# A change to a kernel

A Trainium2 kernel in raw Bass. Each change is traced through the code before it is run; then its result is given, and at the end why.

## The inputs

From the reference program:

~~~python
kernel_name = 'mk_adj_resnorm_d2_adj_r2_2051e1'
_drawn_inputs = setup_inputs
def setup_inputs(seed: int=0):
    np.random.seed(seed)
    _w = jnp.asarray
    def _rec_inputs():
        import jax
        import jax.numpy as jnp
        _gk = jax.random.key(seed)
        x = -0.000929 + 1 * jax.random.normal(jax.random.fold_in(_gk, 1), (8192, 64), jnp.float32)
        _a = jax.random.bernoulli(jax.random.fold_in(_gk, 2), 0.000976562, (8192, 8192))
        _a = jnp.logical_or(_a, jnp.swapaxes(_a, -1, -2))
        _a = jnp.logical_or(_a, jnp.eye(8192, dtype=bool))
        _af = _a.astype(jnp.float32)
        _af = _af * jax.random.uniform(jax.random.fold_in(_gk, 3), (8192, 8192), jnp.float32, 0.05, 0.0423436)
        adj = _af
        return (x, adj)
    x, adj = _rec_inputs()
    def _L0_gnn_setup():
        import jax, jax.numpy as jnp
        import numpy as np
        N, F_IN, F_OUT, K = (8192, 64, 64, 3)
        key = jax.random.key(seed)
        k1, k2, k3, k4 = jax.random.split(key, 4)
        x = jax.random.normal(k1, (N, F_IN), dtype=jnp.float32)
        L_tilde = jax.random.normal(k2, (N, N), dtype=jnp.float32) / np.float32(np.sqrt(N))
        stdv = 1.0 / np.sqrt(F_OUT)
        weights = jax.random.uniform(k3, (K + 1, F_IN, F_OUT), dtype=jnp.float32, minval=-stdv, maxval=stdv)
        bias = jax.random.uniform(k4, (F_OUT,), dtype=jnp.float32, minval=-stdv, maxval=stdv)
        return {'x': x, 'L_tilde': L_tilde, 'weights': weights, 'bias': bias}
    _L0_gnn_all = _L0_gnn_setup()
    _L0_gnn_in = {k: v for k, v in _L0_gnn_all.items() if k in ('weights', 'bias')}
    del _L0_gnn_all
    def _L1_gnn_setup():
        import jax, jax.numpy as jnp
        import numpy as np
        N = 5000
        DIM = 64
        F_CONST = 1.0
        B_CONST = 0.1
        R_CONST = 0.01
        key = jax.random.key(seed)
        k1, k2 = jax.random.split(key)
        t = jnp.zeros((1,), dtype=jnp.float32)
        x = jax.random.uniform(k1, (N, DIM), dtype=jnp.float32)
        A = jax.random.uniform(k2, (N, N), dtype=jnp.float32)
        return {'t': t, 'x': x, 'A': A}
    _L1_gnn_all = _L1_gnn_setup()
    _L1_gnn_in = {k: v for k, v in _L1_gnn_all.items() if k in ('t',)}
    del _L1_gnn_all
    return {'x': x, 'adj': adj, 'L0_gnn_weights': _L0_gnn_in['weights'], 'L0_gnn_bias': _L0_gnn_in['bias'], 'L1_gnn_t': _L1_gnn_in['t']}
def setup_inputs(seed=0):
    import zlib
    import numpy as np
    out = dict(_drawn_inputs(seed))
    spreads = {}
    factors = {}
    for name, (base, spread) in spreads.items():
        noise = np.random.default_rng([zlib.crc32(name.encode()), seed]).standard_normal(out[name].shape)
        drawn = base * np.exp(spread * noise) if base else spread * noise
        out[name] = jnp.asarray(drawn.astype(out[name].dtype))
    for name, factor in factors.items():
        out[name] = (out[name] * factor).astype(out[name].dtype)
    return out
~~~

## The kernel

This version passes the check below. Lines that stand in the diff are not repeated here, as marked.

~~~python
from contextlib import ExitStack
import concourse.bass as bass
from concourse import mybir
P = 128
ALU = mybir.AluOpType
F32 = mybir.dt.float32
F32R = mybir.dt.float32r
ACT = mybir.ActivationFunctionType
AX_X = mybir.AxisListType.X
SLOTS = 4
CUT = (0, 6, 8, 9)
TURN, USE = 2, (4, 4, 6, 7)
EPS = 1e-5
F_CONST, B_CONST, R_CONST = 1.0, 0.1, 0.01
# ... lines 15 to 20 stand in the diff
        self.diagonal = sweep in DIAGONAL
        latest = max(0, (n if isinstance(n, int) else CUT[sweep]) - 1)
        use = USE[before[0]] if before else 0
        self.turn_at, self.use_at = min(TURN, latest), min(use, latest)
        self.work_at = tuple(min(k, latest) for k in range(4, use))
def rows(eng, nb):
    yield Row(DOWN, 0, nb - 1, None)
    with eng.Fori(1, nb) as r:
        yield Row(DOWN, r, nb - 1, (DOWN, r - 1))
    before = (DOWN, nb - 1)
    for n in range(CUT[UP2]):
        yield Row(UP2, nb - 1 - n, n, before)
        before = (UP2, nb - 1 - n)
    with eng.Fori(CUT[UP2], nb) as n:
        yield Row(UP2, (nb - 1) - n, n, (UP2, nb - n))
    before = (UP2, 0)
    for n in range(CUT[DOWN3]):
        yield Row(DOWN3, n, n, before)
        before = (DOWN3, n)
    with eng.Fori(CUT[DOWN3], nb - 1) as n:
        yield Row(DOWN3, n, n, (DOWN3, n - 1))
    yield Row(DOWN3, nb - 1, nb - 1, (DOWN3, nb - 2))
    yield Row(LAST, 0, nb - 1, (DOWN3, nb - 1))
    with eng.Fori(1, nb - CUT[LAST]) as r:
        yield Row(LAST, r, (nb - 1) - r, (LAST, r - 1))
    for n in range(CUT[LAST] - 1, -1, -1):
        yield Row(LAST, nb - 1 - n, n, (LAST, nb - 2 - n))
def blocks(eng, row):
    first = max(2, row.use_at + 1)
    if isinstance(row.n, int) and row.n <= first:
        yield from range(max(1, row.n))
        return
    yield from range(first)
    with eng.Fori(first, row.n) as k:
        yield k
def at(k, position):
    return isinstance(k, int) and k == position
def column(row, k, nb):
    if row.sweep == DOWN:
        return (row.r + 1 + k) % nb
    if row.sweep == UP2:
        return (nb - 1) - k
    if row.sweep == DOWN3:
        return k
    return row.r + 1 + k
class Count:
    def __init__(self, eng, name, top, start=0):
        self.eng, self.top = eng, top
        self.reg = eng.alloc_register(name)
        eng.reg_mov(self.reg, start)
    def value(self):
        return self.eng.snap(self.reg, min_val=0, max_val=self.top)
    def add(self, by=1):
        self.eng.reg_add(self.reg, self.reg, by)
def chebyshev_program(nc: bass.Bass, a_blocks, x_rows, x_cols, weights, bias, out):
    nb, _, _, _, wide = a_blocks.shape
    tiles = wide // P
    half = tiles // 2
# ... lines 79 to 84 stand in the diff
            return ctx.enter_context(nc.sbuf_tensor(name, shape, dtype))
        def psum(name, shape):
            return ctx.enter_context(nc.psum_tensor(name, shape, F32))
        def sem(name):
            return ctx.enter_context(nc.semaphore(name))
        a_ring = sb("a_ring", [P, SLOTS, tiles * wide])
        a_diag = sb("a_diag", [P, 2, tiles * wide])
        a_high = sb("a_high", [P, 2, tiles * wide], F32R)
# ... lines 93 to 102 stand in the diff
        sq = sb("sq", [P, tiles, feat])
        stat = sb("stat", [P, 2, tiles])
        eps = sb("eps", [P, 1])
        acc = psum("acc", [P, 2, wide])
        turned = psum("turned", [P, tiles, P])
        s_x = [sem(f"s_x{c}") for c in range(4)]
        s_const = sem("s_const")
        s_ident = sem("s_ident")
        s_opinit = sem("s_opinit")
        s_slot = [sem(f"s_slot{i}") for i in range(SLOTS)]
        s_landed = sem("s_landed")
        s_diag = sem("s_diag")
        s_high = sem("s_high")
        s_low = sem("s_low")
        s_high_d = sem("s_high_d")
        s_low_d = sem("s_low_d")
# ... lines 119 to 124 stand in the diff
        s_result = sem("s_result")
        s_bank = sem("s_bank")
        s_var = sem("s_var")
        s_std = sem("s_std")
        s_out = sem("s_out")
        def staging(sweep, col, t):
            if sweep == LAST:
                return (staged[:, t, 0].rearrange("p (a f) -> p a f", a=2),
                        operand[:, col, t, :, NOW[LAST], :])
            return (staged[:, t].rearrange("p a f -> p (a f)"),
                    operand[:, col, t].rearrange("p a s f -> p (a s f)"))
        block = ctx.enter_context(nc.Block())
        @block.sync
# ... lines 138 to 143 stand in the diff
            def step(sweep):
                if sweep == DOWN:
                    sp.reg_add(col_at, col_at, 1)
                    sp.reg_alu(col_at, col_at, nb, op=ALU.mod)
                    sp.reg_alu(edge, col_at, row_at, op=ALU.is_equal)
                    sp.reg_add(row_at, row_at, edge)
                    sp.reg_add(col_at, col_at, edge)
                    sp.reg_add(col_at, col_at, edge)
                    sp.reg_alu(col_at, col_at, nb, op=ALU.mod)
                elif sweep == UP2:
                    sp.reg_alu(col_at, col_at, 1, op=ALU.subtract)
                    sp.reg_alu(edge, col_at, row_at, op=ALU.is_equal)
                    sp.reg_alu(row_at, row_at, edge, op=ALU.subtract)
                    sp.reg_alu(row_at, row_at, 0, op=ALU.max)
                    sp.reg_alu(edge, edge, nb, op=ALU.mult)
                    sp.reg_alu(col_at, col_at, edge, op=ALU.max)
                    sp.reg_alu(col_at, col_at, nb - 1, op=ALU.min)
                elif sweep == DOWN3:
                    sp.reg_add(col_at, col_at, 1)
                    sp.reg_alu(edge, col_at, row_at, op=ALU.is_equal)
                    sp.reg_add(row_at, row_at, edge)
                    sp.reg_alu(edge, edge, -nb, op=ALU.mult)
                    sp.reg_add(col_at, col_at, edge)
                    sp.reg_alu(col_at, col_at, 0, op=ALU.max)
                else:
                    sp.reg_add(col_at, col_at, 1)
                    sp.reg_alu(edge, col_at, nb, op=ALU.is_equal)
                    sp.reg_add(row_at, row_at, edge)
                    sp.reg_alu(col_at, col_at, nb, op=ALU.mod)
                    sp.reg_alu(edge, edge, row_at, op=ALU.mult)
# ... lines 174 to 187 stand in the diff
                    sp.dma_start(a_ring[:, s, :],
# ... lines 189 to 195 stand in the diff
                quad(DOWN)
            triangle = off_diagonal // 2 // SLOTS
# ... lines 198 to 205 stand in the diff
            sp.wait_ge(s_out, 16 * nb)
        @block.scalar
        def _(act):
            def load_diagonal(r, place):
                act.dma_start(a_diag[:, place, :], a_blocks[r, r].rearrange("p t i -> p (t i)")
                              ).then_inc(s_diag, 16)
            for c in range(4):
                part = slice(c * nb // 4, (c + 1) * nb // 4)
                act.dma_start(natural[:, part], x_rows[:, part]).then_inc(s_x[c], 16)
            act.dma_start(cols[feat:P], x_cols.rearrange("f (b i) -> f b i", i=wide)).then_inc(s_const, 16)
            load_diagonal(0, 0)
            act.dma_start(bias_all[:, :], bias.rearrange("(a f) -> a f", a=1).broadcast_to([P, feat])
                          ).then_inc(s_const, 16)
            act.wait_ge(s_ident, 5)
            act.dma_start(turn_w[0:feat, 0, 0:feat], weights[1]).then_inc(s_const, 16)
            act.dma_start(turn_w[feat:P, 0, 0:feat], weights[0]).then_inc(s_const, 16)
            act.dma_start(turn_w[0:feat, 2, 0:feat], weights[3]).then_inc(s_const, 16)
            act.dma_start(turn_w[feat:P, 2, 0:feat], weights[2]).then_inc(s_const, 16)
# ... lines 224 to 240 stand in the diff
                        act.wait_ge(*ready())
                    part = slice(g * half * wide, (g + 1) * half * wide)
                    act.activation(high[:, part], source[:, part], ACT.Copy).then_inc(done, 1)
                if handled[0] >= 2:
                    freed.add(tiles)
            def stage(sweep):
                col = act.snap(col_at, min_val=0, max_val=nb - 1)
                for t in range(half):
                    if handled[0] >= 1:
                        act.wait_ge(s_tile, tile_freed.value() + (t + 1))
                    place, source = staging(sweep, col, t)
                    act.activation(place, source, ACT.Copy).then_inc(s_staged_a, 1)
                if handled[0] >= 1:
# ... lines 254 to 265 stand in the diff
                act.activation(stat[:, 1, :], stat[:, 1, :], ACT.Sqrt, scale=1.0 / feat, bias=eps[:, 0:1]
                               ).then_inc(s_std, 1)
            for row in rows(act, nb):
                for k in blocks(act, row):
                    if at(k, row.use_at) and row.before:
# ... lines 271 to 290 stand in the diff
                    slot_no.add()
                    act.reg_alu(slot_no.reg, slot_no.reg, SLOTS, op=ALU.mod)
                if row.before and row.before[0] == LAST:
# ... lines 294 to 308 stand in the diff
            act.dma_start(out[nb - 1], natural[:, nb - 1]).then_inc(s_out, 16)
        @block.gpsimd
# ... lines 311 to 316 stand in the diff
                for side in sides:
                    rows_of_side = slice(side * feat, (side + 1) * feat)
                    nc.gpsimd.affine_select(out=turn_w[rows_of_side, kind, feat:P],
                                            in_=turn_w[rows_of_side, kind, feat:P],
                                            compare_op=ALU.not_equal, fill=1.0, base=0,
                                            pattern=[[-1, feat]], channel_multiplier=1).then_inc(s_ident, 1)
            closed = Count(pool, "closed", many)
            tile_freed = Count(pool, "tile_freed", many)
            col_at = pool.alloc_register("col_at")
            handled = [0]
            pool.wait_ge(s_ident, 5)
            pool.wait_ge(s_opinit, 1)
            def wait_for_result():
                pool.wait_ge(s_result, closed.value())
            def stage(sweep):
                col = pool.snap(col_at, min_val=0, max_val=nb - 1)
# ... lines 333 to 339 stand in the diff
                handled[0] += 1
# ... lines 341 to 356 stand in the diff
                    pool.reg_mov(col_at, row.r)
                    if at(row.n, 0) and row.before:
                        wait_for_result()
                    stage(row.sweep)
# ... lines 361 to 368 stand in the diff
                x = total.value()
                high, low = a_high[:, x % 2, :], a_low[:, x % 2, :]
# ... lines 371 to 390 stand in the diff
                    last = nc.tensor.matmul(turned[:, t, :], turn_in[:, t * P:(t + 1) * P],
                                            turn_w[:, sweep, :], start=True, stop=True)
                last.then_inc(s_turned, 1)
            for row in rows(pe, nb):
                number = row_no.value()
                bank, bank_before = number % 2, (number + 1) % 2
                if row.before:
                    pe.wait_ge(s_bank, banks.value())
                    banks.add()
                for k in blocks(pe, row):
# ... lines 401 to 415 stand in the diff
        def _(dve):
            nc.vector.memset(operand[:, :, :, :, 1, :].bitcast(F32), 0.0)
            for c in range(4):
                part = slice(c * nb // 4, (c + 1) * nb // 4)
                dve.wait_ge(s_x[c], 16)
                nc.vector.tensor_copy(operand[:, part, :, 0, 0, :], natural[:, part])
                dve.drain()
                last = nc.vector.tensor_tensor(operand[:, part, :, 1, 0, :], natural[:, part],
                                               operand[:, part, :, 0, 0, :], ALU.subtract)
            last.then_inc(s_opinit, 1)
            dve.sem_inc(s_bank, 1)
            total = Count(dve, "total", many)
            ring = Count(dve, "ring", many)
# ... lines 429 to 446 stand in the diff
                dve.drain()
                nc.vector.scalar_tensor_tensor(out=h[:], in0=mean.unsqueeze(2).broadcast_to([P, tiles, feat]),
                                               scalar=-1.0 / feat, in1=h[:], op0=ALU.mult, op1=ALU.add)
                dve.drain()
            def square():
                nc.vector.tensor_tensor(sq[:], h[:], h[:], ALU.mult)
                dve.drain()
                nc.vector.tensor_reduce(out=stat[:, 1, :], in_=sq[:], op=ALU.add, axis=AX_X
                                        ).then_inc(s_var, 1)
                norms.add()
            def normalise(r):
                dve.wait_ge(s_std, norms.value())
                nc.vector.reciprocal(stat[:, 0, :], stat[:, 1, :])
                dve.drain()
                return nc.vector.tensor_tensor(natural[:, r], h[:],
                                               stat[:, 0, :].unsqueeze(2).broadcast_to([P, tiles, feat]),
                                               ALU.mult)
            def gather_result(sweep, r, bank):
                now = NOW[sweep]
                mine, other = halves[now], halves[1 - now]
                if sweep in DIAGONAL:
                    nc.vector.tensor_copy(turn_in[other], cols[other, r])
                if sweep == DOWN:
                    nc.vector.tensor_copy(turn_in[mine], acc[mine, bank]).then_inc(s_turnin, 1)
                elif sweep == LAST:
                    nc.vector.tensor_copy(turn_in[other], acc[other, bank])
                    nc.vector.tensor_tensor(turn_in[mine], acc[mine, bank], cols[mine, r], ALU.add
                                            ).then_inc(s_turnin, 1)
                else:
                    nc.vector.scalar_tensor_tensor(out=turn_in[mine], in0=acc[mine, bank], scalar=2.0,
                                                   in1=cols[mine, r], op0=ALU.mult, op1=ALU.add
                                                   ).then_inc(s_turnin, 1)
            def store_operand(r, side, value):
                nc.vector.tensor_copy(operand[:, r, :, 0, side, :], value)
                dve.drain()
                return nc.vector.tensor_tensor(operand[:, r, :, 1, side, :], value,
                                               operand[:, r, :, 0, side, :], ALU.subtract)
            def work_on(step, sweep, r, number):
                by_rows, share = turned[:, :, feat:P], turned[:, :, 0:feat]
                if step == 0:
                    dve.wait_ge(s_turned, number)
                if sweep == DOWN3:
                    if step == 0:
                        nc.vector.tensor_tensor(h[:], natural[:, r], share, ALU.add)
                        dve.drain()
                        center()
                    elif step == 1:
                        square()
                elif sweep == LAST:
                    outer = stat[:, 0, :]
                    if step == 0:
                        nc.vector.tensor_tensor(sq[:], natural[:, r], by_rows, ALU.mult)
                        nc.vector.tensor_scalar(h[:], natural[:, r], -B_CONST, F_CONST, ALU.mult, ALU.add)
                        dve.drain()
                        nc.vector.tensor_reduce(out=outer, in_=sq[:], op=ALU.add, axis=AX_X)
                        dve.drain()
                    elif step == 1:
                        nc.vector.scalar_tensor_tensor(
                            out=h[:], in0=outer.unsqueeze(2).broadcast_to([P, tiles, feat]),
                            scalar=-R_CONST, in1=h[:], op0=ALU.mult, op1=ALU.add)
                        dve.drain()
                        nc.vector.tensor_tensor(h[:], h[:], natural[:, r], ALU.add)
                        dve.drain()
                    else:
                        center()
                        square()
            def store_result(sweep, r, number):
                side = 1 - NOW[sweep]
                by_rows, share = turned[:, :, feat:P], turned[:, :, 0:feat]
                if sweep in (DOWN, UP2):
                    dve.wait_ge(s_turned, number)
                    store_operand(r, side, by_rows).then_inc(s_result, 1)
                    if sweep == DOWN:
                        nc.vector.tensor_tensor(natural[:, r], natural[:, r], share, ALU.add)
                        dve.drain()
                        nc.vector.tensor_tensor(natural[:, r], natural[:, r],
                                                bias_all[:].unsqueeze(1).broadcast_to([P, tiles, feat]), ALU.add)
                elif sweep == DOWN3:
                    normalise(r)
                    dve.drain()
                    store_operand(r, side, natural[:, r]).then_inc(s_result, 1)
                else:
                    normalise(r).then_inc(s_result, 1)
            def keep_sums(sweep, r, bank):
                now = NOW[sweep]
                mine, other = halves[now], halves[1 - now]
                if sweep in (DOWN, UP2):
                    nc.vector.scalar_tensor_tensor(out=cols[other, r], in0=acc[other, bank], scalar=2.0,
                                                   in1=cols[other, r], op0=ALU.mult, op1=ALU.subtract)
                    nc.vector.tensor_copy(cols[mine, r], turn_in[mine]).then_inc(s_bank, 1)
                elif sweep == DOWN3:
                    nc.vector.tensor_copy(cols[other, r], acc[other, bank]).then_inc(s_bank, 1)
                else:
                    dve.sem_inc(s_bank, 1)
            for row in rows(dve, nb):
# ... lines 542 to 548 stand in the diff
                        dve.drain()
                        if sweep in (UP2, LAST) and at(before, nb - 1):
                            dve.wait_ge(s_zeroed, 1)
                        else:
                            dve.wait_ge(s_tile, blocks_before * tiles)
                        if sweep == DOWN:
                            dve.wait_ge(s_const, 6 * 16)
                        gather_result(sweep, before, bank_before)
                    for step, position in enumerate(row.work_at):
                        if at(k, position):
                            work_on(step, *row.before, number)
                    if at(k, row.use_at) and row.before:
# ... lines 561 to 585 stand in the diff
            dve.wait_ge(s_zeroed, 2)
            gather_result(LAST, nb - 1, (4 * nb + 1) % 2)
            for step in range(3):
                work_on(step, LAST, nb - 1, 4 * nb)
            store_result(LAST, nb - 1, 4 * nb)
def kernel(x, adj, L0_gnn_weights, L0_gnn_bias, L1_gnn_t):
    import numpy as np
    import concourse.bacc as bacc
    from concourse.bass_utils import run_bass_kernel_spmd
    n, feat = x.shape
    wide = 512
    nb, tiles = n // wide, wide // P
    adj, x = np.asarray(adj), np.asarray(x)
    a_blocks = np.ascontiguousarray(
        adj.reshape(nb, wide, nb, tiles, P).transpose(0, 2, 4, 3, 1))
    x_rows = np.ascontiguousarray(x.reshape(nb, tiles, P, feat).transpose(2, 0, 1, 3))
    arrays = {"a_blocks": a_blocks, "x_rows": x_rows, "x_cols": np.ascontiguousarray(x.T),
              "weights": np.ascontiguousarray(L0_gnn_weights), "bias": np.ascontiguousarray(L0_gnn_bias)}
    nc = bacc.Bacc("TRN2", target_bir_lowering=False, num_devices=1)
    args = [nc.dram_tensor(k, v.shape, F32, kind="ExternalInput").ap() for k, v in arrays.items()]
    out = nc.dram_tensor("out", (nb, P, tiles, feat), F32, kind="ExternalOutput").ap()
    chebyshev_program(nc, *args, out)
    result = run_bass_kernel_spmd(nc, [arrays], core_ids=[0])
    got = result.results[0]["out"]
    return np.ascontiguousarray(got.transpose(0, 2, 1, 3).reshape(n, feat))
~~~

## The check

Each version is built for the chip and then run in the instruction-level simulator with its race detector on. The run must end, and the outputs must be finite and agree with the reference within bounds. A version can fail by a data race, a semaphore race, a deadlock, NaN or inf, wrong values, a read of memory that it has not written, or a refusal by the build. The simulator fills memory that was never written with NaN and refuses most reads of bytes that still belong to an earlier tile.

## Change 1, to the kernel above

~~~diff
--- before.py
+++ after.py
@@ -15,6 +15,7 @@
 DOWN, UP2, DOWN3, LAST = range(4)
 NOW = (0, 1, 0, 1)
 DIAGONAL = (DOWN, DOWN3)
+SPLIT_HALVES = (2, 2, 2, 1)
 class Row:
     def __init__(self, sweep, r, n, before):
         self.sweep, self.r, self.n, self.before = sweep, r, n, before
@@ -79,6 +80,7 @@
     feat = x_cols.shape[0]
     off_diagonal = nb * (nb - 1)
     assert feat == 64 and wide == 512 and (off_diagonal // 2) % SLOTS == 0
+    before_last = off_diagonal * 2 + 2 * nb
     many = 4 * nb * nb * tiles
     with ExitStack() as ctx:
         def sb(name, shape, dtype=F32):
@@ -93,10 +95,12 @@
         a_low = sb("a_low", [P, 2, tiles * wide], F32R)
         operand = sb("operand", [P, nb, tiles, 2, 2, feat], F32R)
         staged = sb("staged", [P, tiles, 2, 2 * feat], F32R)
+        staged_again = sb("staged_again", [P, tiles, 2, feat])
+        staged_last = sb("staged_last", [P, half, 2, feat])
         cols = sb("cols", [P, nb, wide])
         natural = sb("natural", [P, nb, tiles, feat])
         turn_in = sb("turn_in", [P, wide])
-        zero = sb("zero", [P, wide])
+        zero = sb("zero", [P, P])
         bias_all = sb("bias_all", [P, feat])
         turn_w = sb("turn_w", [P, 4, P])
         h = sb("h", [P, tiles, feat])
@@ -119,6 +123,8 @@
         s_staged_a = sem("s_staged_a")
         s_staged_p = sem("s_staged_p")
         s_tile = sem("s_tile")
+        s_again_in = sem("s_again_in")
+        s_again = sem("s_again")
         s_zeroed = sem("s_zeroed")
         s_turnin = sem("s_turnin")
         s_turned = sem("s_turned")
@@ -138,6 +144,7 @@
         def _(sp):
             quads = Count(sp, "quads", many)
             former = Count(sp, "former", many)
+            former_last = Count(sp, "former_last", many)
             row_at, col_at, edge = (sp.alloc_register(name) for name in ("row_at", "col_at", "edge"))
             sp.reg_mov(row_at, 0)
             sp.reg_mov(col_at, 1)
@@ -174,14 +181,16 @@
                     sp.reg_add(col_at, col_at, edge)
                     sp.reg_alu(edge, edge, 1, op=ALU.min)
                     sp.reg_add(col_at, col_at, edge)
-            def quad(sweep, first=False):
-                q, f = quads.value(), former.value()
+            def quad(sweep, first=False, by_tensor=False):
+                q, f = quads.value(), (former_last if by_tensor else former).value()
                 for s in range(SLOTS):
                     if not first or s == SLOTS - 1:
                         oldest = (s + 1) % SLOTS
                         sp.wait_ge(s_slot[oldest], 16 * (q if oldest else q + 1))
                         sp.sem_inc(s_landed, 1)
-                    if not first:
+                    if by_tensor:
+                        sp.wait_ge(s_tile, f * (SLOTS * tiles) + (before_last + (s + 1)) * tiles)
+                    elif not first:
                         sp.wait_ge(s_low, f * (SLOTS * 2) + (s + 1) * 2)
                     r = sp.snap(row_at, min_val=0, max_val=nb - 1)
                     c = sp.snap(col_at, min_val=0, max_val=nb - 1)
@@ -189,7 +198,9 @@
                                  a_blocks[r, c].rearrange("p t i -> p (t i)")).then_inc(s_slot[s], 16)
                     step(sweep)
                 quads.add()
-                if not first:
+                if by_tensor:
+                    former_last.add()
+                elif not first:
                     former.add()
             quad(DOWN, first=True)
             with sp.Fori(1, off_diagonal // SLOTS) as _q:
@@ -198,8 +209,13 @@
             for sweep, start in ((UP2, (nb - 2, nb - 1)), (DOWN3, (1, 0)), (LAST, (0, 1))):
                 sp.reg_mov(row_at, start[0])
                 sp.reg_mov(col_at, start[1])
-                with sp.Fori(0, triangle) as _q:
+                if sweep != LAST:
+                    with sp.Fori(0, triangle) as _q:
+                        quad(sweep)
+                else:
                     quad(sweep)
+                    with sp.Fori(1, triangle) as _q:
+                        quad(sweep, by_tensor=True)
             for s in range(1, SLOTS):
                 sp.wait_ge(s_slot[s], 16 * (off_diagonal // SLOTS + 3 * triangle))
                 sp.sem_inc(s_landed, 1)
@@ -224,17 +240,17 @@
             total = Count(act, "total", many)
             ring = Count(act, "ring", many)
             slot_no = Count(act, "slot_no", SLOTS - 1)
-            diag = Count(act, "diag", many)
             loads = Count(act, "loads", many)
+            agains = Count(act, "agains", many)
             closed = Count(act, "closed", many)
             norms = Count(act, "norms", many)
             freed = Count(act, "freed", many)
             tile_freed = Count(act, "tile_freed", many)
             col_at = act.alloc_register("col_at")
             handled = [0]
-            def round_block(source, ready, done):
+            def round_block(sweep, source, ready, done):
                 high = a_high[:, total.value() % 2, :]
-                for g in range(2):
+                for g in range(SPLIT_HALVES[sweep]):
                     if handled[0] >= 2:
                         act.wait_ge(s_tile, freed.value() + (g + 1) * half)
                     if g == 0:
@@ -254,12 +270,6 @@
                     tile_freed.add(tiles)
                 total.add()
                 handled[0] += 1
-            def diagonal_block(first):
-                if first:
-                    loads.add()
-                place = (loads.value() + 1) % 2
-                round_block(a_diag[:, place, :], lambda: (s_diag, 16 * loads.value()), s_high_d)
-                diag.add()
             def deviation():
                 norms.add()
                 act.wait_ge(s_var, norms.value())
@@ -271,20 +281,22 @@
                         sweep, before = row.before
                         if sweep in (DOWN3, LAST):
                             deviation()
-                        if sweep in DIAGONAL:
-                            diagonal_block(first=False)
-                            act.reg_mov(col_at, before)
                         closed.add()
+                        if sweep == DOWN:
+                            act.wait_ge(s_turned, closed.value())
+                            act.activation(staged_again[:, :, 1, :], turned[:, :, feat:P], ACT.Copy
+                                           ).then_inc(s_again_in, 1)
                         if sweep != LAST:
                             act.wait_ge(s_result, closed.value())
-                        if sweep in DIAGONAL:
-                            stage(sweep)
+                        if sweep == DOWN3:
+                            act.activation(staged_again[:, :, 1, :], natural[:, before], ACT.Copy
+                                           ).then_inc(s_again_in, 1)
                     if at(row.n, 0):
                         break
                     if handled[0] == 0:
                         act.wait_ge(s_opinit, 1)
                     slot = slot_no.value()
-                    round_block(a_ring[:, slot, :], lambda: (s_landed, ring.value() + 1), s_high)
+                    round_block(row.sweep, a_ring[:, slot, :], lambda: (s_landed, ring.value() + 1), s_high)
                     act.reg_mov(col_at, column(row, k, nb))
                     stage(row.sweep)
                     ring.add()
@@ -294,15 +306,21 @@
                     act.wait_ge(s_result, closed.value())
                     act.dma_start(out[row.before[1]], natural[:, row.before[1]]).then_inc(s_out, 16)
                 if row.diagonal:
-                    split_before = diag.value()
-                    diagonal_block(first=True)
+                    place = loads.value() % 2
+                    loads.add()
+                    count = loads.value()
+                    round_block(row.sweep, a_diag[:, place, :], lambda: (s_diag, count * 16), s_high_d)
                     act.reg_mov(col_at, row.r)
                     stage(row.sweep)
                     if not (row.sweep == DOWN3 and at(row.r, nb - 1)):
                         act.reg_mov(col_at, (row.r + 1) % nb)
-                        if row.before:
-                            act.wait_ge(s_low_d, split_before * 2)
-                        load_diagonal(act.snap(col_at, min_val=0, max_val=nb - 1), loads.value() % 2)
+                        if row.before and row.before[0] in DIAGONAL:
+                            agains.add()
+                            act.wait_ge(s_again, agains.value())
+                        elif row.before:
+                            agains.add()
+                            act.wait_ge(s_again, nb)
+                        load_diagonal(act.snap(col_at, min_val=0, max_val=nb - 1), count % 2)
             deviation()
             closed.add()
             act.wait_ge(s_result, closed.value())
@@ -311,6 +329,8 @@
         def _(pool):
             nc.gpsimd.memset(zero[:], 0.0)
             nc.gpsimd.memset(eps[:], EPS)
+            nc.gpsimd.memset(staged_again[:], 0.0)
+            nc.gpsimd.memset(staged_last[:], 0.0)
             nc.gpsimd.memset(turn_w[:], 0.0).then_inc(s_ident, 1)
             pool.wait_ge(s_ident, 1)
             for kind, sides in ((DOWN, (0,)), (UP2, (1,)), (LAST, (0, 1))):
@@ -333,7 +353,10 @@
                 for t in range(half, tiles):
                     if handled[0] >= 1:
                         pool.wait_ge(s_tile, tile_freed.value() + (t + 1))
-                    place, source = staging(sweep, col, t)
+                    if sweep == LAST:
+                        place, source = staged_last[:, t - half, 1, :], natural[:, col, t, :]
+                    else:
+                        place, source = staging(sweep, col, t)
                     nc.gpsimd.tensor_copy(place, source).then_inc(s_staged_p, 1)
                 if handled[0] >= 1:
                     tile_freed.add(tiles)
@@ -341,16 +364,11 @@
             for row in rows(pool, nb):
                 for k in blocks(pool, row):
                     if at(k, row.use_at) and row.before:
-                        sweep, before = row.before
                         closed.add()
-                        if sweep in DIAGONAL:
-                            pool.reg_mov(col_at, before)
-                            wait_for_result()
-                            stage(sweep)
                     if at(row.n, 0):
                         break
                     pool.reg_mov(col_at, column(row, k, nb))
-                    if at(k, row.use_at) and row.before and row.before[0] not in DIAGONAL:
+                    if at(k, row.use_at) and row.before and row.before[0] != LAST:
                         wait_for_result()
                     stage(row.sweep)
                 if row.diagonal:
@@ -361,8 +379,10 @@
         @block.tensor
         def _(pe):
             total = Count(pe, "total", many)
+            slot_no = Count(pe, "slot_no", SLOTS - 1)
             ring = Count(pe, "ring", many)
             diag = Count(pe, "diag", many)
+            agains = Count(pe, "agains", many)
             row_no = Count(pe, "row_no", many)
             banks = Count(pe, "banks", many, start=1)
             def multiply(sweep, bank, start, on_diagonal=False):
@@ -371,20 +391,38 @@
                 count, split = (diag, s_low_d) if on_diagonal else (ring, s_low)
                 y = count.value()
                 for t in range(tiles):
-                    if t % half == 0:
-                        pe.wait_ge(split, y * 2 + (t // half + 1))
+                    g = t // half
+                    if t % half == 0 and g < SPLIT_HALVES[sweep]:
+                        pe.wait_ge(split, y + (g + 1))
                     pe.wait_ge(s_staged_a if t < half else s_staged_p, x * half + (t % half + 1))
                     part = slice(t * wide, (t + 1) * wide)
-                    nc.tensor.matmul(acc[:, bank, :], staged[:, t, 0, :], high[:, part],
-                                     start=start and t == 0, stop=False, skip_group_check=True)
-                    last = nc.tensor.matmul(acc[:, bank, :], staged[:, t, 0, :], low[:, part],
-                                            start=False, stop=False, skip_group_check=True)
-                    if sweep != LAST:
-                        last = nc.tensor.matmul(acc[:, bank, :], staged[:, t, 1, :], high[:, part],
-                                                start=False, stop=False, skip_group_check=True)
+                    if g < SPLIT_HALVES[sweep]:
+                        passes = [(staged[:, t, 0, :], high[:, part]), (staged[:, t, 0, :], low[:, part]),
+                                  (staged[:, t, 1, :], high[:, part])]
+                        if sweep == LAST:
+                            passes.pop()
+                    else:
+                        passes = [(staged_last[:, t - half].rearrange("p s f -> p (s f)"),
+                                   a_ring[:, slot_no.value(), part])]
+                    for n, (stationary, moving) in enumerate(passes):
+                        last = nc.tensor.matmul(acc[:, bank, :], stationary, moving,
+                                                start=start and t == n == 0, stop=False,
+                                                skip_group_check=True)
                     last.then_inc(s_tile, 1)
                 total.add()
-                count.add()
+                count.add(SPLIT_HALVES[sweep])
+                if not on_diagonal:
+                    slot_no.add()
+                    pe.reg_alu(slot_no.reg, slot_no.reg, SLOTS, op=ALU.mod)
+            def multiply_again(bank):
+                place = agains.value() % 2
+                agains.add()
+                pe.wait_ge(s_again_in, agains.value())
+                for t in range(tiles):
+                    last = nc.tensor.matmul(acc[:, bank, :], staged_again[:, t].rearrange("p s f -> p (s f)"),
+                                            a_diag[:, place, t * wide:(t + 1) * wide],
+                                            start=False, stop=False, skip_group_check=True)
+                last.then_inc(s_again, 1)
             def turn(sweep, number):
                 pe.wait_ge(s_turnin, number)
                 for t in range(tiles):
@@ -401,15 +439,17 @@
                     if at(k, row.turn_at) and row.before:
                         turn(row.before[0], number)
                     if at(k, row.use_at) and row.before and row.before[0] in DIAGONAL:
-                        multiply(row.before[0], bank_before, False, on_diagonal=True)
+                        multiply_again(bank_before)
                     if at(row.n, 0):
                         break
                     multiply(row.sweep, bank, at(k, 0))
                 if row.diagonal:
                     multiply(row.sweep, bank, at(row.n, 0), on_diagonal=True)
                 elif at(row.n, 0):
-                    nc.tensor.matmul(acc[:, bank, :], zero[:, 0:P], zero[:, :], start=True, stop=False,
-                                     skip_group_check=True).then_inc(s_zeroed, 1)
+                    for t in range(tiles):
+                        last = nc.tensor.matmul(acc[:, bank, t * P:(t + 1) * P], zero[:], zero[:], start=True,
+                                                stop=False, skip_group_check=True)
+                    last.then_inc(s_zeroed, 1)
                 row_no.add()
             turn(LAST, 4 * nb)
         @block.vector
@@ -429,18 +469,19 @@
             slot_no = Count(dve, "slot_no", SLOTS - 1)
             diag = Count(dve, "diag", many)
             loads = Count(dve, "loads", many)
+            agains = Count(dve, "agains", many)
             row_no = Count(dve, "row_no", many)
             norms = Count(dve, "norms", many)
             halves = (slice(0, feat), slice(feat, P))
-            def split_block(source, count, ready, done):
+            def split_block(sweep, source, count, ready, done):
                 x, y = total.value(), count.value()
-                for g in range(2):
+                for g in range(SPLIT_HALVES[sweep]):
                     part = slice(g * half * wide, (g + 1) * half * wide)
-                    dve.wait_ge(ready, y * 2 + (g + 1))
+                    dve.wait_ge(ready, y + (g + 1))
                     nc.vector.tensor_tensor(a_low[:, x % 2, part], source[:, part],
                                             a_high[:, x % 2, part], ALU.subtract).then_inc(done, 1)
                 total.add()
-                count.add()
+                count.add(SPLIT_HALVES[sweep])
             def center():
                 mean = stat[:, 0, :]
                 nc.vector.tensor_reduce(out=mean, in_=h[:], op=ALU.add, axis=AX_X)
@@ -542,7 +583,6 @@
                 number = row_no.value()
                 bank_before = (number + 1) % 2
                 blocks_before = total.value()
-                multiplied = blocks_before
                 for k in blocks(dve, row):
                     if at(k, row.turn_at) and row.before:
                         sweep, before = row.before
@@ -561,25 +601,22 @@
                         sweep, before = row.before
                         if row.sweep == DOWN3:
                             nc.vector.tensor_copy(operand[:, row.r, :, :, 1, :],
-                                                  zero[:].rearrange("p (t a f) -> p t a f", a=2, f=feat))
+                                                  zero[:, 0:feat].unsqueeze(1).unsqueeze(1).broadcast_to(
+                                                      [P, tiles, 2, feat]))
                             dve.drain()
                         store_result(sweep, before, number)
-                        if sweep in DIAGONAL:
-                            place = (loads.value() + 1) % 2
-                            split_block(a_diag[:, place, :], diag, s_high_d, s_low_d)
-                            multiplied = total.value()
                     if at(row.n, 0):
                         break
-                    split_block(a_ring[:, slot_no.value(), :], ring, s_high, s_low)
+                    split_block(row.sweep, a_ring[:, slot_no.value(), :], ring, s_high, s_low)
                     slot_no.add()
                     dve.reg_alu(slot_no.reg, slot_no.reg, SLOTS, op=ALU.mod)
                 if row.diagonal:
+                    split_block(row.sweep, a_diag[:, loads.value() % 2, :], diag, s_high_d, s_low_d)
                     loads.add()
-                    place = (loads.value() + 1) % 2
-                    split_block(a_diag[:, place, :], diag, s_high_d, s_low_d)
                 if row.before:
                     if row.before[0] in DIAGONAL:
-                        dve.wait_ge(s_tile, multiplied * tiles)
+                        agains.add()
+                        dve.wait_ge(s_again, agains.value())
                     keep_sums(*row.before, bank_before)
                 row_no.add()
             dve.drain()
~~~

### Trace

1. The diff, in order. Sizes: nb = 16, tiles = 4, half = 2, wide = 512, off_diagonal = 240, triangle = 30.
   - `SPLIT_HALVES = (2, 2, 2, 1)`: halves rounded and split per block.
   - `before_last = off_diagonal * 2 + 2 * nb` = 512.
   - New `staged_again`, `staged_last` (F32); `zero` shrinks to [P, P]; new `s_again_in`, `s_again`.
   - SP: `quad(by_tensor=True)` for LAST waits on `s_tile`.
   - ACT: the second diagonal round is gone; it copies `turned` or `natural` into `staged_again`; new diagonal load waits.
   - Pool: two memsets; LAST stages from `natural`; waits moved.
   - PE: `multiply` with raw `a_ring` in LAST, `multiply_again`, zeroing in four chunks.
   - DVE: split counts, broadcast zero source, wait on `s_again`.

2. Space, in bytes per partition. a_ring 32768, a_diag, a_high and a_low 49152, operand 65536, staged 4096, staged_again 2048, staged_last 1024, cols 32768, natural 16384, turn_in 2048, zero 512, bias_all 256, turn_w 2048, h and sq 2048, stat and eps 36. Total 210724. The Trainium skill's SBUF page gives about 208 KiB usable. It fits, with about 2,100 left.

3. Does the second diagonal product stay correct? It used to restage the whole operand. Now `staged_again[:, :, 1, :]` holds the new value and side 0 is zero from the memset. DOWN and DOWN3 have NOW = 0, so the result side is 1. Partitions 64..127 of `acc` gain the product and 0..63 gain zero. `keep_sums` reads only `acc[other, bank]`, which is 64..127. For DOWN the value is `turned[:, :, feat:P]`, the same as `by_rows`; for DOWN3 it is `natural[:, before]` after `s_result`. The values match.

4. Who initialises side 0? Pool issues both memsets before the `turn_w` memset that increments `s_ident`; ACT has passed `act.wait_ge(s_ident, 5)` before its first write, and PE waits on `s_again_in` from ACT. The Pool queue is strict FIFO, and that increment stands for all eight cores finishing in turn. The zero half of `staged_last` reaches PE through `s_staged_p`. Written before read.

5. Diagonal slots. Load 1 goes to place 0. Row DOWN 0: place 0, count 1, next load to place 1. Row DOWN r: count = r+1, and the next load overwrites load r, whose last reader is again number r, issued in row r. ACT's `agains` is r there, so `s_again >= r`. Row DOWN 15 waits for 15 and overwrites load 15. DOWN3 row 0 follows UP2: `agains` becomes 16 and the wait is `nb` = 16, overwriting load 16. DOWN3 row 1 waits for 17. PE's `place = agains.value() % 2` gives 0, 1, 0, agreeing with the loads. Only one diagonal DMA is outstanding, since `count * 16` is awaited before the next load. Closed.

6. Can ACT overwrite `staged_again` while PE reads it? In row r+1 the previous again is r, awaited at row r's load. DOWN3 row 15 issues no load; the write in LAST row 0 follows `act.wait_ge(s_result, closed.value())`, and DVE reaches that increment after its own `s_again` wait for 31 at the end of row 15. Ordered. UP2 n = 0 follows DOWN 15's wait for 15. Ordered too.

7. Can PE overwrite `turned` while ACT reads? The next `turn` comes after `multiply_again`, which waits on `s_again_in`, incremented by that ACT read. Ordered.

8. ACT and DVE both read `turned`. DVE waits `s_turned` and copies `by_rows`; ACT waits `s_turned` and copies the same half. `turned` is 4·128·4 = 2048 bytes, one bank, and nothing orders the two reads. The skill's PSUM page says a ScalarE read with a VectorE read of one bank and quadrant collides on hardware. No write is in the pair, so it is no ordinary memory race. Whether the check reports two reads as a bank conflict is not settled by the printed lines. This stays open.

9. Split counts. ACT increments `s_high` by SPLIT_HALVES per block; DVE waits `y + (g + 1)` and adds the same number; PE likewise. Before LAST the off-diagonal halves are 480·2 = 960. The first LAST block waits for 961, the second for 962. `s_low_d` only counts DOWN and DOWN3, two each.

10. Double buffers. In LAST, ACT with g = 0 waits for two tiles of block x-2, exactly the readers of the first half. PE reads neither `high` nor `low` in t = 2, 3. Closed.

11. SP in LAST. The first quad has f = 119 and waits `s_low` 119·8 + 2 to 119·8 + 8 = 960, DOWN3's final blocks. The next has former_last = 0 and waits `s_tile` (512 + s + 1)·4. Tiled blocks before LAST: 240 + 120 + 120 + 32 = 512, and agains do not increment `s_tile`. For s = 0 that is 2052, the end of LAST block 0. The last quad has f = 28: 28·16 + (512 + 4)·4 = 2512, block 115's end of 120. PE's end also implies the ACT and DVE reads. PE's `slot_no` advances only off the diagonal, as theirs do. No later landing is needed for the block awaited, so no cycle.

12. LAST values. Tiles 0, 1 give hi and lo operands in the two halves; tiles 2, 3 put `natural` in 64..127 and zero below. `turn_w[LAST]` has identities on both sides and sums them. Raw F32 `a_ring` with F32 `staged_last` is a plain fp32 product, N = 512, one bank. `natural[:, col]` for col > r is still DOWN3's result, since LAST overwrites earlier rows only. Column 15 is read at k = 14 of row 0, after Pool's wait at use_at = 6.

13. Pool's moved waits. UP2 n = 0 breaks without waiting; UP2 n = 1 has use_at 0 and waits for 17 before staging column 15. DOWN3 row 0 waits in the diagonal branch at n = 0. DOWN3 row n reads column n-1 at k = n-1, at or after use_at = min(6, n-1). DOWN row r reads column r-1 at k = 14. All covered.

14. Chunked zeroing. Four 128-column matmuls write the whole bank with zeros. Each `start=True` clears bits, not data, and no later matmul accumulates on that result: UP2 15 and LAST 15 have no again. The increment on the last one covers the earlier ones, as matmuls complete in order. The broadcast of `zero[:, 0:feat]` has shape [P, 4, 2, 64], equal to its destination.

15. Deadlock with ACT waiting on `s_turned`? PE turns at k = 2, needing blocks 0 and 1 only; ACT has staged those before k = 4. In UP2 n = 0 all meet at k = 0 and DVE gathers first. PE's again needs ACT's copy, which needs only `turn`. No cycle.

16. Weighing. Counts, buffers and values close. The riskiest new access is ACT's copy of `turned`; against writes it is closed by `pe.wait_ge(s_again_in, agains.value())`. The remaining doubt is its read beside DVE's read of the same bank, a hardware hazard the simulator may or may not report. The forecast is a pass, with a bank conflict as the first alternative.

Verdict before the run: it passes the check (chance of passing: 70 in 100).

### Result

The version failed with a data race.

~~~text
PsumBankConflict: PSUM bank conflict (core 0): Activation READ(turned) and the earlier DVE READ(turned) both use PSUM bank 2, partitions 0-31, and nothing orders them: the earlier instruction is DVE instruction #52 and engine Activation is only synchronized with DVE instructions through #48.
Prior Instruction I-27273 : DVE TensorCopy out=[dt.float32r@operand_set:R[DVE_tmp_27280][[16384, 128], [256, 4], [1, 64]]] in=[dt.float32@turned_set+64:[[512, 128], [128, 4], [1, 64]]] 
Current Instruction I-1448 : ACT Activation wait:S[s_turned]>=R[Activation_Activation_closed_snap_1445] out=[dt.float32@staged_again_set+64:[[512, 128], [128, 4], [1, 64]]] in=[dt.float32@turned_set+64:[[512, 128], [128, 4], [1, 64]], 0, 1, 0] func=ActivationFunctionType.Copy  update:S[s_again_in]++1
~~~

## Trying a fix

Step 8 found it: ACT's copy `turned[:, :, feat:P]` waits only for `s_turned`, which DVE's `tensor_copy`, instruction #52, shares; DVE is synchronized through #48. Three DVE reads of bank 2 need order. Waiting on `s_result` would miss the later `share` read, so DVE waits for ACT.

~~~diff
--- before.py
+++ after.py
@@ -557,4 +557,6 @@
                 if sweep in (DOWN, UP2):
                     dve.wait_ge(s_turned, number)
+                    if sweep == DOWN:
+                        dve.wait_ge(s_again_in, number)
                     store_operand(r, side, by_rows).then_inc(s_result, 1)
                     if sweep == DOWN:
~~~

ACT increments `s_again_in` once per DOWN row, so counts 1 to 16 equal `number`, and all three DVE reads follow the copy. The copy needs only `s_turned`, and ACT waits for `s_result` after it, so no cycle arises. The next copy follows the next turn, which follows DVE's `s_turnin`. No space is added. The remaining risk is a fault in the later sweeps that the early stop hid; a pass is likely. Chance of passing: 83 in 100.

The patched version passed the check.

The run confirms that one wait closes the reported pair, and no later fault appeared; the patched version was not run on a chip. The patch cures: all three DVE reads follow ACT's copy. It gives up their overlap with that copy and keeps the whole change. DOWN3's copy reads `natural` in SBUF and needs no such wait. The fix section's "DVE is synchronized through #48" misreads the message: Activation is synchronized with DVE instructions only through #48.

## Why change 1 failed

The Trainium skill's PSUM page decides: two engines may not use one bank and quadrant at once, reads against reads included. Before the change ACT waited for `s_result` and staged from SBUF, so the printed lines had no ACT read of `turned` here.

A run on a chip would be harmed if the reads overlapped in time: that page measured the pair raising `PSUM_COLLISION`, and colliding readers mostly getting wrong data. This kernel on a chip: not run.

The trace in hindsight. Step 8 found the exact pair, its bank and the missing order, then wrote "Whether the check reports two reads as a bank conflict is not settled by the printed lines. This stays open." The PSUM page cited in that step counts reads against reads, and the check runs with the race detector on. With both waits on `s_turned` and ACT's `s_result` wait after its copy, that was reason enough to forecast a failure by a data race.

Step 16 then called it "a hardware hazard the simulator may or may not report" and ranked it below a pass, although it was the only suspicion left unclosed.

Step 7 is right about the next PE write, but that order does not cover the DVE read. The recounts of step 2 (210724 bytes, about 2,100 left), step 5 (waits of 15, 16, 17) and step 11 (960, 2052, 2512) hold.

To carry over. When a change gives an engine an access to a PSUM bank and quadrant that another engine also uses, look for a wait, or a chain of waits, that orders the two accesses, whichever bytes they touch; sharing one producer semaphore does not order them, and the absence of a write does not excuse them.
